# Layer 0: one source-row gather per iteration replaced by a TensorE selection from on-chip node rows, with the loads, splits, semaphores and PSUM regions it needs

A Trainium2 kernel in raw Bass, reviewed for correctness before it was run.

## The reference

~~~python
import numpy as np
import jax
import jax.numpy as jnp
def _softmax(x, axis=-1):
    return jax.nn.softmax(x, axis=axis)
def _gelu(x):
    return jax.nn.gelu(x, approximate=True)
def _silu(x):
    return jax.nn.silu(x)
def _sigmoid(x):
    return jax.nn.sigmoid(x)
def _layernorm(x, axis=-1, eps=1e-05):
    m = jnp.mean(x, axis=axis, keepdims=True)
    v = jnp.var(x, axis=axis, keepdims=True)
    return (x - m) / jnp.sqrt(v + eps)
def _scatter_add(tgt, idx, src, axis=0):
    return tgt.at[idx].add(src)
def _segment_sum(src, seg, n):
    return jax.ops.segment_sum(src, seg, n)
kernel_name = 'mk_gnn_resnorm_d2_gnn_r8_4248de'
def setup_inputs(seed: int=0):
    np.random.seed(seed)
    _w = jnp.asarray
    def _rec_inputs():
        import jax
        import jax.numpy as jnp
        _gk = jax.random.key(seed)
        x = -0.0001006 + 1 * jax.random.normal(jax.random.fold_in(_gk, 1), (12500, 48), jnp.float32)
        src = jax.random.randint(jax.random.fold_in(_gk, 2), (200000,), 0, 12500, jnp.int32)
        dst = jax.random.randint(jax.random.fold_in(_gk, 3), (200000,), 0, 12500, jnp.int32)
        _o = jnp.argsort(dst, stable=True)
        src = src[_o]
        dst = dst[_o]
        edge_attr_32 = 0.000189758 + 1.00013 * jax.random.normal(jax.random.fold_in(_gk, 12), (200000, 32), jnp.float32)
        edge_attr_48 = -4.21973e-05 + 0.999841 * jax.random.normal(jax.random.fold_in(_gk, 13), (200000, 48), jnp.float32)
        return (x, src, dst, edge_attr_32, edge_attr_48)
    x, src, dst, edge_attr_32, edge_attr_48 = _rec_inputs()
    def _L0_gnn_setup():
        import jax, jax.numpy as jnp
        import numpy as np
        N_NODES = 12500
        key = jax.random.key(seed)
        k1, k2, k3, k4, k5, k6 = jax.random.split(key, 6)
        node_dim, edge_dim, hidden = (48, 32, 128)
        E = 200000
        x = jax.random.normal(k1, (N_NODES, node_dim), dtype=jnp.float32)
        edge_index = jax.random.randint(k2, (2, E), 0, N_NODES, dtype=jnp.int64)
        edge_attr = jax.random.normal(k3, (E, edge_dim), dtype=jnp.float32)
        in_dim = 2 * node_dim + edge_dim
        s1 = 1.0 / np.sqrt(in_dim)
        s2 = 1.0 / np.sqrt(hidden)
        W1 = jax.random.uniform(k4, (in_dim, hidden), minval=-s1, maxval=s1, dtype=jnp.float32)
        b1 = jax.random.uniform(k5, (hidden,), minval=-s1, maxval=s1, dtype=jnp.float32)
        W2 = jax.random.uniform(k6, (hidden, node_dim), minval=-s2, maxval=s2, dtype=jnp.float32)
        b2 = jnp.zeros((node_dim,), dtype=jnp.float32)
        return {'x': x, 'edge_index': edge_index, 'edge_attr': edge_attr, 'W1': W1, 'b1': b1, 'W2': W2, 'b2': b2}
    _L0_gnn_all = _L0_gnn_setup()
    _L0_gnn_in = {k: v for k, v in _L0_gnn_all.items() if k in ('W1', 'b1', 'W2', 'b2')}
    del _L0_gnn_all
    def _L1_gnn_setup():
        import jax, jax.numpy as jnp
        import numpy as np
        N_NODES = 12500
        N_EDGES = 200000
        D_FEAT = 48
        key = jax.random.key(seed)
        k1, k2, k3, k4 = jax.random.split(key, 4)
        node_feat = jax.random.normal(k1, (N_NODES, D_FEAT), dtype=jnp.float32)
        edge_feat = jax.random.normal(k2, (N_EDGES, D_FEAT), dtype=jnp.float32)
        src = jax.random.randint(k3, (N_EDGES,), 0, N_NODES, dtype=jnp.int32)
        dst = jax.random.randint(k4, (N_EDGES,), 0, N_NODES, dtype=jnp.int32)
        eps = jnp.zeros((1,), dtype=jnp.float32)
        return {'node_feat': node_feat, 'edge_feat': edge_feat, 'src': src, 'dst': dst, 'eps': eps}
    _L1_gnn_all = _L1_gnn_setup()
    _L1_gnn_in = {k: v for k, v in _L1_gnn_all.items() if k in ('eps',)}
    del _L1_gnn_all
    return {'x': x, 'src': src, 'dst': dst, 'edge_attr_32': edge_attr_32, 'edge_attr_48': edge_attr_48, 'L0_gnn_W1': _L0_gnn_in['W1'], 'L0_gnn_b1': _L0_gnn_in['b1'], 'L0_gnn_W2': _L0_gnn_in['W2'], 'L0_gnn_b2': _L0_gnn_in['b2'], 'L1_gnn_eps': _L1_gnn_in['eps']}
def reference(x, src, dst, edge_attr_32, edge_attr_48, L0_gnn_W1, L0_gnn_b1, L0_gnn_W2, L0_gnn_b2, L1_gnn_eps):
    import jax
    import jax.numpy as jnp
    def _L0_gnn_ref(x, edge_index, edge_attr, W1, b1, W2, b2):
        import jax, jax.numpy as jnp
        import numpy as np
        N_NODES = 12500
        src, dst = (edge_index[0], edge_index[1])
        x_i = x[dst]
        x_j = x[src]
        tmp = jnp.concatenate([x_i, x_j, edge_attr], axis=1)
        h = jax.nn.relu(tmp @ W1 + b1)
        msg = h @ W2 + b2
        out = jax.ops.segment_sum(msg, dst, num_segments=N_NODES)
        return out
    def _L1_gnn_ref(node_feat, edge_feat, src, dst, eps):
        import jax, jax.numpy as jnp
        import numpy as np
        N_NODES = 12500
        N_EDGES = 200000
        D_FEAT = 48
        m = jax.nn.relu(node_feat[src] + edge_feat)
        neigh = jax.ops.segment_sum(m, dst, num_segments=N_NODES)
        return (1.0 + eps[0]) * node_feat + neigh
    edge_index = jnp.stack([src, dst])
    x = _layernorm(x + _L0_gnn_ref(x, edge_index, edge_attr_32, L0_gnn_W1, L0_gnn_b1, L0_gnn_W2, L0_gnn_b2), axis=-1)
    x = _layernorm(x + _L1_gnn_ref(x, edge_attr_48, src, dst, L1_gnn_eps), axis=-1)
    return x
_drawn_inputs = setup_inputs
def setup_inputs(seed=0):
    import zlib
    import numpy as np
    out = dict(_drawn_inputs(seed))
    spreads = {'L0_gnn_b2': (0.0, 0.1)}
    factors = {}
    for name, (base, spread) in spreads.items():
        noise = np.random.default_rng([zlib.crc32(name.encode()), seed]).standard_normal(out[name].shape)
        drawn = base * np.exp(spread * noise) if base else spread * noise
        out[name] = jnp.asarray(drawn.astype(out[name].dtype))
    for name, factor in factors.items():
        out[name] = (out[name] * factor).astype(out[name].dtype)
    return out
~~~

## The kernel before

This version passed the check below.

Parts that the change does not touch are left out, as marked.

~~~python
from contextlib import ExitStack
import concourse.bass as bass
from concourse import mybir
F32 = mybir.dt.float32
F32R = mybir.dt.float32r
I32 = mybir.dt.int32
U32 = mybir.dt.uint32
ALU = mybir.AluOpType
ACT = mybir.ActivationFunctionType
AX = mybir.AxisListType
N = 12500
D = 48
DE = 32
H = 128
E = 200000
P = 128
TILES = 4
GE = P * TILES
UNROLL = 4
WIN = 48
GROUPS = -(-E // GE)
ITERS = -(-GROUPS // UNROLL)
LAST = GROUPS - 1 - (ITERS - 1) * UNROLL
SLOTS = ITERS * UNROLL
EPAD = SLOTS * GE
HALVES = SLOTS // 2
CHUNKS = 10
CN = N // CHUNKS
CB = 10
NP = CN // CB
PAIRS = SLOTS // 2
PARTS = 2
PICKS = 3
HB = CB // 2
PIECES = 2 * CHUNKS
EARLY = CHUNKS - 1
NORM_ITER = ITERS - 1 - 2 * EARLY
ACCW = P * ITERS
XROWS = N + 1
TROWS = -(-(XROWS + P) // P) * P
NORM_EPS = 1e-5
UNITS = [(m, c) for m in range(PICKS) for c in range(CHUNKS)]
FEW = 2
SHARES = {PICKS: (UNITS[0:8], UNITS[8:15], UNITS[15:23], UNITS[23:30]),
          FEW: (UNITS[0:6], UNITS[6:12], UNITS[12:17], UNITS[17:20]), 0: ((), (), (), ())}
ROUND = 1.5 * 2 ** 23
FIRST = 4
SRC_AT = PIECES * HB * D - SLOTS * TILES
assert CHUNKS * NP * CB == N and NP <= P and ACCW >= N and ITERS <= P and CB * D <= GE and WIN + D + DE == P
assert TROWS // P * D <= ACCW and UNROLL * GE <= SRC_AT
assert all(HB * D * (i - NORM_ITER + 1) <= SRC_AT + UNROLL * TILES * i for i in range(NORM_ITER, ITERS))
def build(nc, x, xT, src_tiles, dst_tiles, dst_groups, e32, e48, w1, w2, b1, b2, eps, ident, iota, center, normed,
          src_rows, src_columns, places, earlier, spare, out):
    ctx = ExitStack()
    with ctx:
        def sb(name, shape, dt=F32):
            return ctx.enter_context(nc.sbuf_tensor(name, shape, dt))
        def pb(name, shape, dt=F32):
            return ctx.enter_context(nc.psum_tensor(name, shape, dt))
        def sem(name):
            return ctx.enter_context(nc.semaphore(name))
        def sems(name, n):
            return [sem(f"{name}{k}") for k in range(n)]
        x1_dram = nc.dram_tensor("x1_dram", (N, D), F32, kind="Internal").ap()
        table = [nc.dram_tensor(f"table{n}_dram", (TROWS, D), F32, kind="Internal").ap() for n in range(2)]
# ... lines 66 to 123 left out
        same = sb("same", [P, P])
        same_earlier = sb("same_earlier", [P, P])
        n_earlier = sb("n_earlier", [P, 1])
        to_spare = sb("to_spare", [P, 1])
        target = sb("target", [P, 1], U32)
        addend = sb("addend", [P, D])
        ps_t = [pb(f"ps_t{k}", [P, GE]) for k in range(2)]
        ps_h = [pb(f"ps_h{k}", [H, GE]) for k in range(2)]
        ps_awin = pb("ps_a", [P, H])
        ps_a = ps_awin[0:WIN, :]
        ps_iota = ps_awin[:, 0:WIN]
        ps_m = pb("ps_m", [P, TILES, D])
        ps_sums = pb("ps_sums", [P, WIN])
        ps_s = [ps_sums[0:D, :], ps_sums[P // 2:P // 2 + D, :]]
        ps_nodes = pb("ps_nodes", [P, GE])
        ps_picked = [ps[:, 0:CB * D] for ps in (*ps_h, ps_t[0])]
        ps_place = [ps_t[1][0:NP, 0:P], ps_m[0:NP, :, :].rearrange("p t f -> p (t f)")[:, 0:P]]
        ps_row, ps_merged = ps_t[1][:, 0:P], ps_h[1][:, 0:D]
        s_dst_g = sem("s_dst_g")
        s_dst_t = sem("s_dst_t")
        s_ident = sem("s_ident")
        s_normed = sem("s_normed")
        s_const = sem("s_const")
        s_set = sem("s_set")
        s_table = sem("s_table")
        s_spread = sem("s_spread")
        s_wide = sem("s_wide")
        s_windows = sem("s_windows")
        s_n_wide = sem("s_n_wide")
        s_known = sem("s_known")
        s_prologue = sem("s_prologue")
        s_general = sem("s_general")
        s_passed = sem("s_passed")
        s_xT = sem("s_xT")
        s_x = sem("s_x")
        s_x1 = sem("s_x1")
        s_out = sem("s_out")
        s_iota = sem("s_iota")
        s_first_src = sem("s_first_src")
        s_src = sem("s_src")
        s_listed = sem("s_listed")
        N_CONST = 15
        def layer_sems(n):
            per_slot = {"edges": 2, "window": UNROLL, "rows": UNROLL}
            counts = ("onehot", "awin", "stat", "trans", "edgeT", "pre", "h", "msgp", "sum", "msg", "seg", "acc",
                      "parts", "zeroed", "column", "row", "places", "ten", "picked", "staged", "nodes",
                      "resid", "square", "var", "std", "rstd", "norm")
            return {**{w: sems(f"s{n}_{w}", k) for w, k in per_slot.items()}, **{w: sem(f"s{n}_{w}") for w in counts}}
        def general_sems(n):
            counts = ("zeroed", "table", "idx", "edges", "dst", "rows", "trans", "edgeT", "pre", "h", "msgp", "sum",
                      "msg", "row", "same", "merged", "addend", "added", "step")
            return {w: sem(f"g{n}_{w}") for w in counts}
        S0, S1 = layer_sems(0), layer_sems(1)
        G0, G1 = general_sems(0), general_sems(1)
        block = ctx.enter_context(nc.Block())
        def wait_group(eng, s, i, u, back=0):
            if UNROLL * i + u - back < 0:
                return
            eng.wait_ge(s, i * UNROLL + (u - back + 1))
        def wait_count(eng, s, h, per, n):
            if isinstance(h, int) and per * h + n <= 0:
# ... lines 185 to 187 left out
            body(0)
            with eng.Fori(1, count) as i:
                body(i)
        def chunk_of(i):
            late = i - NORM_ITER
            return divmod(late, 2) if 0 <= late < 2 * EARLY else None
        def layer(body, tail):
            for g in range(GROUPS + tail):
                i, u = divmod(g, UNROLL)
                body(i, u, chunk_of(i), chunk_of(i - 1))
        def picks_of(j):
            return 0 if j >= ITERS else PICKS if j <= NORM_ITER else FEW
        def picks_to(j, m):
            return sum(picks_of(k) for k in range(j)) + m + 1
        def is_group(i, u):
            return 0 <= i * UNROLL + u < GROUPS
        def number(piece, after=0):
            return piece[0] * 2 + (piece[1] + after)
        def gathered(S, i, u):
            return TILES - 1 if S is S1 and u < picks_of(i) else TILES
        def landed(S, i, u):
            return 16 * sum(gathered(S, k, u) for k in range(i + 1))
        def groups_of(i):
            return range(LAST + 1 if last_iteration(i) else UNROLL)
        def first_iteration(i):
            return isinstance(i, int) and i == 0
        def last_iteration(i):
            return isinstance(i, int) and i == ITERS - 1
        def first_nodes(eng, held, name, i):
            fresh = [eng.alloc_register(f"{name}{i}_{u}") for u in range(UNROLL)]
            eng.load(fresh, base_row[0:1, i * UNROLL:(i + 1) * UNROLL])
            values = [eng.snap(r, donate=True).with_bounds(min_val=0, max_val=N - WIN) for r in fresh]
# ... lines 220 to 223 left out
        def by_width(eng, general, windowed):
# ... lines 225 to 228 left out
            with eng.Else():
                windowed()
        def one(t, piece):
            return t[:, bass.ds(number(piece), 1)]
        def nodes_in_psum(piece):
            bank = ps_t[0] if piece == (EARLY, 1) else ps_nodes
            return bank[0:NP, 0:HB * D].unsqueeze(1)
        def chunks_of(nodes):
            return nodes.rearrange("p (c h) n -> p c (h n)", h=2)
        def by_chunk(sums):
            return sums[0:D, 0:N].rearrange("d (c n) -> d c n", c=CHUNKS)
        def by_node(dram):
            return dram.rearrange("(c p k) f -> p c (k f)", c=CHUNKS, p=NP)
        def store_chunk(sp, n, c):
            S, dram, nodes, done = ((S0, x1_dram, feats, s_x1), (S1, out, resid, s_out))[n]
            sp.wait_ge(S["norm"], number((c, 1), 1))
            sp.dma_start(by_node(dram)[:, bass.ds(c, 1)], chunks_of(nodes)[:, bass.ds(c, 1)]).then_inc(done, 16)
        @block.sync
        def _(sp):
            def load_e32(done, half, slot):
                sp.dma_start(edge[:, slot:slot + 2, :, 2 * D:P].rearrange("p g t f -> p (g t) f"),
                             e32[bass.ds(half, 1), :, :].rearrange("a p (t f) -> (a p) t f", f=DE)).then_inc(done, 16)
            def load_e48(done, half, slot):
                sp.dma_start(e48_sb[:, slot:slot + 2, :, :].rearrange("p g t f -> p (g t f)"),
                             e48[bass.ds(half, 1), :, :].rearrange("a p n -> (a p) n")).then_inc(done, 16)
            first = FIRST * UNROLL * TILES
            sp.dma_start(src_all[:, 0:first], src_tiles[:, 0:first]).then_inc(s_first_src, 16)
            sp.dma_start(dst_g, dst_groups).then_inc(s_dst_g, 16)
            sp.dma_start(dst_t, dst_tiles).then_inc(s_dst_t, 16)
            held = []
            def loads0(i, c):
                starts = first_nodes(sp, held, "first", i)
                for u in groups_of(i):
                    if u % 2 == 0:
                        wait_group(sp, S0["trans"], i, u + 1, back=UNROLL)
                        load_e32(S0["edges"][u // 2], i * 2 + u // 2, u)
                    else:
                        wait_group(sp, S0["awin"], i, u, back=UNROLL)
                    sp.dma_start(x_win[:, u, :], xT[:, bass.ds(starts[u], WIN)]).then_inc(S0["window"][u], 16)
                if c is not None:
                    store_chunk(sp, 0, c)
            def loads1(i, c):
                for h in range(2):
                    wait_group(sp, S1["sum"], i, 2 * h + 1, back=UNROLL)
                    load_e48(S1["edges"][h], i * 2 + h, 2 * h)
                if first_iteration(i):
                    store_chunk(sp, 0, EARLY)
                if c is not None:
                    store_chunk(sp, 1, c)
            def loads_and_stores(loads):
                for i in range(1, ITERS):
                    stored = i - NORM_ITER - 3
                    loads(i, stored // 2 if stored >= 0 and stored % 2 == 0 else None)
            def windowed():
# ... lines 283 to 294 left out
                store_chunk(sp, 1, EARLY)
                sp.wait_ge(s_x1, 16 * CHUNKS)
                sp.wait_ge(s_out, 16 * CHUNKS)
            def general_layer(G, n):
                def loads(h):
# ... lines 300 to 373 left out
        def _(act):
            act.dma_start(ident_sb[:, :], ident).then_inc(s_ident, 16)
            act.dma_start(normed_sb[:, :], normed).then_inc(s_normed, 16)
            for dst, src in ((iota_sb[:, :], iota), (w1_dst[:, :], w1[0:D, :]), (w2_sb[:, :], w2), (b1_sb[:, :], b1),
                             (places_sb[:, :], places), (b2_sb[:, :], b2.to_broadcast([P, D])), (res_scale[:, :], eps.to_broadcast([P, 1])),
                             (center_sb[:, :], center), (w_full[:, :], w1), (earlier_sb[:, :], earlier),
                             (spare_sb[:, :], spare)):
                act.dma_start(dst, src).then_inc(s_const, 16)
            for u in range(UNROLL):
                act.dma_start(w_edge[D:P, u, :], w1[D:P, :]).then_inc(s_const, 16)
            act.wait_ge(s_const, 16 * N_CONST)
            def squares(S, slot, centred):
                nc.scalar.activation(square[:, slot:slot + 1, :], centred, ACT.Square).then_inc(S["square"], 1)
            def deviations(S, c):
                act.wait_ge(S["var"], number(c, 1))
                nc.scalar.activation(one(std, c), one(var, c), ACT.Sqrt, bias=norm_eps[0:NP, :], scale=1.0 / D).then_inc(S["std"], 1)
            def squares_of_sums(n, S, c):
                act.wait_ge(S["resid" if n else "nodes"], number(c, 1))
                squares(S, c[1], one(resid, c) if n else nodes_in_psum(c))
            def stage(S, i, c):
                act.wait_ge(S["acc"], i * UNROLL)
                nc.scalar.activation(staged[:, :].unsqueeze(1), by_chunk(acc)[:, bass.ds(c, 1), :], ACT.Copy).then_inc(S["staged"], 1)
            def steps0(i, u, c, before):
                if is_group(i, u):
                    wait_group(act, S0["trans"], i, u)
                    nc.scalar.activation(edgeT[:, u % 2, :], ps_t[u % 2][:, :], ACT.Copy).then_inc(S0["edgeT"], 1)
                    wait_group(act, S0["awin"], i, u)
                    nc.scalar.activation(w_edge[0:WIN, u, :], ps_a[:, :], ACT.Copy).then_inc(S0["stat"], 1)
                if before is not None and u == 1:
                    squares_of_sums(0, S0, before)
                if before is not None and u == 2:
                    deviations(S0, before)
                if is_group(i, u - 1):
                    v = (u - 1) % UNROLL
                    wait_group(act, S0["pre"], i, u, back=1)
                    nc.scalar.activation(hT[:, v % 2, :], ps_h[v % 2][:, :], ACT.Relu, bias=b1_sb[:, :]).then_inc(S0["h"], 1)
                if c is not None and c[1] == 0 and u == 3:
                    stage(S0, i, c[0])
            def place_column(j, m):
                if j == 1:
                    act.wait_ge(S1["row"], m + 1)
                nc.scalar.activation(place_col[:, m:m + 1], col_place[:, bass.ds(j * UNROLL + m, 1)], ACT.Copy).then_inc(S1["column"], 1)
            def steps1(i, u, c, before):
                j, m = (i + 1 + u // 2, (u + 2) % UNROLL)
                if m < picks_of(j):
                    place_column(j, m)
                if before is not None and u == 1:
                    squares_of_sums(1, S1, before)
                if is_group(i, u):
                    wait_group(act, S1["sum"], i, u)
                    nc.scalar.activation(msg[:, u, :, :], pre1[:, u, :, :], ACT.Relu).then_inc(S1["msg"], 1)
                if c is not None and c[1] == 0 and u == 2:
                    stage(S1, i, c[0])
                if before is not None and u == 2:
                    deviations(S1, before)
            def windowed():
                for n, S, steps, tail in ((0, S0, steps0, 1), (1, S1, steps1, 0)):
                    layer(steps, tail)
                    if n == 0:
                        nc.scalar.activation(ps_iota, iota_sb[:, :], ACT.Copy).then_inc(s_iota, 1)
                    for h in range(2):
                        squares_of_sums(n, S, (EARLY, h))
                    for h in range(2):
                        deviations(S, (EARLY, h))
                    if n == 0:
                        act.wait_ge(s_listed, 1)
                        for m in range(PICKS):
                            place_column(0, m)
                        for m in range(PICKS - 1):
                            place_column(1, m)
            def norm(S):
                for m in range(PIECES + 1):
                    if m < PIECES:
                        if m >= 2:
                            act.wait_ge(S["var"], m - 1)
                        act.wait_ge(S["resid"], m + 1)
                        squares(S, m % 2, one(resid, divmod(m, 2)))
                    if m >= 1:
                        deviations(S, divmod(m - 1, 2))
            def general_steps0(h):
                for u in range(2):
                    wait_count(act, G0["trans"], h, 2, u + 1)
                    nc.scalar.activation(edgeT[:, 0, :], ps_t[0][:, :], ACT.Copy).then_inc(G0["edgeT"], 1)
                    wait_count(act, G0["pre"], h, 2, u + 1)
                    nc.scalar.activation(hT[:, 0, :], ps_h[0][:, :], ACT.Relu, bias=b1_sb[:, :]).then_inc(G0["h"], 1)
            def general_steps1(h):
                for u in range(2):
                    wait_count(act, G1["sum"], h, 2, u + 1)
                    nc.scalar.activation(msg[:, 0, :, :], pre1[:, 0, :, :], ACT.Relu).then_inc(G1["msg"], 1)
            def general():
                peeled(act, general_steps0, HALVES)
                norm(S0)
                peeled(act, general_steps1, HALVES)
                norm(S1)
            act.wait_ge(s_set, 1)
            nc.scalar.activation(root_eps[:, :], norm_eps[:, :], ACT.Sqrt).then_inc(s_table, 1)
            act.wait_ge(s_table, 1)
            by_width(act, general, windowed)
        @block.tensor
        def _(pe):
# ... lines 474 to 477 left out
            pe.wait_ge(s_wide, 1)
            nc.tensor.matmul(ps_t[1][:, 0:UNROLL], lhsT=ones[:, :], rhs=wide[:, :], start=True, stop=True).then_inc(s_n_wide, 1)
            pe.wait_ge(s_ident, 16)
            pe.wait_ge(s_const, 16 * N_CONST)
            def sum_messages(S, i, u, back):
                v = (u - back) % UNROLL
                sums = ps_s[v % 2 if S is S1 else 0]
                if S is S1:
                    wait_group(pe, S["acc"], i, u, back=back + 2)
                wait_group(pe, S["msg"], i, u, back=back)
                for t in range(TILES):
                    last = nc.tensor.matmul(sums, lhsT=msg[:, v, t, :], rhs=edge[:, v, t, 0:WIN],
                                            start=(t == 0), stop=(t == TILES - 1))
                last.then_inc(S["seg"], 1)
            def output_layer(i, u, back):
                v = (u - back) % UNROLL
                wait_group(pe, S0["h"], i, u, back=back)
                for t in range(TILES):
                    last = nc.tensor.matmul(ps_m[:, t, :], lhsT=hT[:, v % 2, t * P:(t + 1) * P], rhs=w2_sb[:, :],
                                            start=True, stop=True)
                last.then_inc(S0["msgp"], 1)
            def steps0(i, u, c, before):
                if is_group(i, u):
                    if u % 2 == 0:
                        pe.wait_ge(S0["edges"][u // 2], i * 16 + 16)
                    wait_group(pe, S0["onehot"], i, u)
                    pe.wait_ge(S0["rows"][u], i * (16 * TILES) + 16 * TILES)
                    for t in range(TILES):
                        if t == TILES - 1:
                            pe.wait_ge(S0["window"][u], i * 16 + 16)
                        last = nc.tensor.transpose(ps_t[u % 2][:, t * P:(t + 1) * P], edge[:, u, t, :], ident_sb[:, :])
                    last.then_inc(S0["trans"], 1)
                    wait_group(pe, S0["stat"], i, u, back=1)
                    nc.tensor.matmul(ps_a[:, :], lhsT=x_win[:, u, :], rhs=w1_dst[:, :], start=True, stop=True).then_inc(S0["awin"], 1)
                if is_group(i, u - 3):
                    sum_messages(S0, i, u, 3)
                if is_group(i, u - 2):
                    output_layer(i, u, 2)
                if is_group(i, u - 1):
                    v = (u - 1) % UNROLL
                    wait_group(pe, S0["stat"], i, u, back=1)
                    nc.tensor.matmul(ps_h[v % 2][:, :], lhsT=w_edge[:, v, :], rhs=edgeT[:, v % 2, :], start=True, stop=True).then_inc(S0["pre"], 1)
                if before is not None and u == 0:
                    pe.wait_ge(S0["staged"], before[0] + 1)
                    if before != (0, 0):
                        pe.wait_ge(S0["norm"], number(before))
                    to_nodes(S0, staged[:, :], before)
            def sum_last_messages(i, u):
                if is_group(i, u - 1):
                    sum_messages(S1, i, u, 1)
            def steps1(i, u, c, before):
                sum_last_messages(i, u)
                if is_group(i, u):
                    j, m = (i + 1 + u // 2, (u + 2) % UNROLL)
                    if m < picks_of(j):
# ... lines 533 to 537 left out
            def place_row(j, m):
                if m == 2:
                    pe.wait_ge(S1["places"], picks_to(j, 0))
                elif j > 0:
                    pe.wait_ge(S1["places"], picks_to(j - 1, 2 if m == 0 and picks_of(j - 1) > 2 else m))
                pe.wait_ge(S1["column"], picks_to(j, m))
                nc.tensor.transpose(ps_place[m % 2], place_col[:, m:m + 1].to_broadcast([P, NP]), ident_sb[:, :]).then_inc(S1["row"], 1)
            def pick_rows(j, units):
                for m, c in units:
                    if c == 0 and (j == 0 or m == 1 or picks_of(j) < PICKS):
                        pe.wait_ge(S1["places"], picks_to(j, m))
                    for part in range(PARTS):
                        last = nc.tensor.matmul(ps_picked[m], lhsT=at_place[:, m, c, :], rhs=x1_parts[:, c, part, :],
                                                start=(c == 0 and part == 0), stop=(c == CHUNKS - 1 and part == PARTS - 1))
                    if c == CHUNKS - 1:
                        last.then_inc(S1["ten"], 1)
            def to_nodes(S, sums, c):
                for k in range(HB):
                    first = c[1] * HB + k
                    last = nc.tensor.matmul(nodes_in_psum(c)[:, 0, k * D:(k + 1) * D], lhsT=sums[:, first:first + (NP - 1) * CB + 1:CB],
                                            rhs=center_sb[:, :], start=True, stop=True)
                last.then_inc(S["nodes"], 1)
            def last_to_nodes(S):
                pe.wait_ge(S["acc"], GROUPS)
                for h in range(2):
                    to_nodes(S, acc[0:D, EARLY * CN:N], (EARLY, h))
            def windowed():
                layer(steps0, 3)
                last_to_nodes(S0)
                for m in range(PICKS):
                    place_row(0, m)
                pe.wait_ge(S0["parts"], PARTS * PIECES)
                pick_rows(0, UNITS[0:10])
                place_row(1, 0)
                pick_rows(0, UNITS[10:20])
                place_row(1, 1)
                pick_rows(0, UNITS[20:30])
                layer(steps1, 1)
                last_to_nodes(S1)
            def merge_tiles(G, h, u):
                for t in range(TILES):
                    n = u * TILES + t
                    wait_count(pe, G["dst"], h, 2, u + 1)
                    wait_count(pe, G["same"], h, 2 * TILES, n)
                    nc.tensor.transpose(ps_row, dst_f[:, t:t + 1].to_broadcast([P, P]), ident_sb[:, :]).then_inc(G["row"], 1)
                    wait_count(pe, G["addend"], h, 2 * TILES, n)
                    wait_count(pe, G["msg"], h, 2, u + 1)
                    wait_count(pe, G["same"], h, 2 * TILES, n + 1)
                    nc.tensor.matmul(ps_merged, lhsT=same[:, :], rhs=msg[:, 0, t, :], start=True, stop=True).then_inc(G["merged"], 1)
            def general_steps0(h):
                for u in range(2):
                    pe.wait_ge(G0["edges"], h * 16 + 16)
                    wait_count(pe, G0["rows"], h, 64 * TILES, (u + 1) * 32 * TILES)
                    for t in range(TILES):
                        last = nc.tensor.transpose(ps_t[0][:, t * P:(t + 1) * P], edge[:, u, t, :], ident_sb[:, :])
                    last.then_inc(G0["trans"], 1)
                    wait_count(pe, G0["edgeT"], h, 2, u + 1)
                    nc.tensor.matmul(ps_h[0][:, :], lhsT=w_full[:, :], rhs=edgeT[:, 0, :], start=True, stop=True).then_inc(G0["pre"], 1)
                    wait_count(pe, G0["h"], h, 2, u + 1)
                    for t in range(TILES):
                        last = nc.tensor.matmul(ps_m[:, t, :], lhsT=hT[:, 0, t * P:(t + 1) * P], rhs=w2_sb[:, :], start=True, stop=True)
                    last.then_inc(G0["msgp"], 1)
                    merge_tiles(G0, h, u)
            def general_steps1(h):
# ... lines 602 to 609 left out
        def _(dve):
# ... lines 611 to 644 left out
            def list_places(step):
# ... lines 646 to 655 left out
                else:
                    nc.vector.tensor_tensor(col_rest[:, :], col_rest[:, :], src_col, ALU.add).then_inc(s_listed, 1)
            def onehots(S, i, u, numbers):
                nc.vector.tensor_tensor(edge[:, (u + 1) % UNROLL, :, 0:WIN], numbers.unsqueeze(1).to_broadcast([P, TILES, WIN]),
                                        rel[:, bass.ds(i * UNROLL + (u + 1), 1), :].rearrange("p g t -> p (g t)").unsqueeze(2)
                                        .to_broadcast([P, TILES, WIN]), ALU.is_equal).then_inc(S["onehot"], 1)
            starts, held = [], []
            def accumulate(S, i, u, back):
                if (u - back) % UNROLL == 0:
                    starts[:] = first_nodes(dve, held, S["acc"].name, i + (u - back) // UNROLL)
                first = starts[(u - back) % UNROLL]
                if S is S1:
                    wait_group(dve, S["acc"], i, u, back=back + 1)
                wait_group(dve, S["seg"], i, u, back=back)
                nc.vector.tensor_tensor(acc[0:D, bass.ds(first, WIN)], acc[0:D, bass.ds(first, WIN)],
                                        ps_s[(u - back) % 2 if S is S1 else 0], ALU.add).then_inc(S["acc"], 1)
            def add_b2(done, slot):
                nc.vector.tensor_tensor(msg[:, slot, :, :], ps_m[:, :, :], b2_sb[:, :].unsqueeze(1).to_broadcast([P, TILES, D]),
                                        ALU.add).then_inc(done, 1)
            def offset_messages(i, u, back):
                wait_group(dve, S0["msgp"], i, u, back=back)
                add_b2(S0["msg"], (u - back) % UNROLL)
            def zero_sums(read, c, pieces=1):
                dve.wait_ge(read, c * pieces + pieces)
                nc.vector.tensor_copy(by_chunk(acc)[:, bass.ds(c, 1), :], zeros[:, :].unsqueeze(1).to_broadcast([D, 1, CN])).then_inc(S0["zeroed"], 1)
            def steps0(i, u, c, before):
                if (i, u) == (0, 3):
                    dve.wait_ge(s_xT, 16 * CHUNKS)
                if is_group(i, u - 3):
                    accumulate(S0, i, u, 3)
                if i == FIRST:
                    list_places(u)
                if is_group(i, u + 1):
                    onehots(S0, i, u, iota_sb[:, :])
                if is_group(i, u - 2):
                    offset_messages(i, u, 2)
                if c is not None and c[1] == 1 and u == 3:
                    zero_sums(S0["staged"], c[0])
                if before is not None and u == 1:
                    sum_squares(S0, before)
                if before is not None and u == 3:
                    divide(S0, before, in_psum(before), feats)
                    split(before)
            def find_places(j, m):
                dve.wait_ge(S1["row"], picks_to(j, m))
                nc.vector.tensor_tensor(at_place[:, m, :, :], ps_place[m % 2].unsqueeze(1).to_broadcast([NP, CHUNKS, P]),
                                        places_sb[:, :].unsqueeze(2).to_broadcast([NP, CHUNKS, P]), ALU.is_equal).then_inc(S1["places"], 1)
            def select_rows(j, m):
                dve.wait_ge(S1["ten"], picks_to(j, m))
                if j + m > 0:
                    dve.wait_ge(S1["picked"], 2 * picks_to(j, m) - 2)
                nc.vector.scalar_tensor_tensor(picked[:, :, :].rearrange("p f k -> p k f"),
                                               iota_sb[:, 0:CB].unsqueeze(2).to_broadcast([P, CB, D]),
                                               col_rest[:, bass.ds(j * UNROLL + m, 1)], ps_picked[m].rearrange("p (k f) -> p k f", f=D),
                                               ALU.is_equal, ALU.mult).then_inc(S1["picked"], 1)
                dve.wait_ge(S1["picked"], 2 * picks_to(j, m) - 1)
                nc.vector.tensor_reduce(edge[:, m, TILES - 1, D:2 * D], picked[:, :, :], AX.X, ALU.add).then_inc(S1["picked"], 1)
            def steps1(i, u, c, before):
                if is_group(i, u):
                    if u < picks_of(i):
                        dve.wait_ge(S1["picked"], 2 * picks_to(i, u))
                    if u % 2 == 0:
                        dve.wait_ge(S1["edges"][u // 2], i * 16 + 16)
                    dve.wait_ge(S1["rows"][u], landed(S1, i, u))
                    nc.vector.tensor_tensor(pre1[:, u, :, :], edge[:, u, :, D:2 * D], e48_sb[:, u, :, :], ALU.add).then_inc(S1["sum"], 1)
                if is_group(i, u + 1):
                    onehots(S1, i, u, ps_iota)
# ... lines 723 to 741 left out
            def add_residual(S, c):
                dve.wait_ge(S["nodes"], number(c, 1))
                nc.vector.scalar_tensor_tensor(one(resid, c), one(feats, c), res_scale[0:NP, :], nodes_in_psum(c),
                                               ALU.mult, ALU.add).then_inc(S["resid"], 1)
            def sum_squares(S, c):
                dve.wait_ge(S["square"], number(c, 1))
                nc.vector.tensor_reduce(flat(one(var, c)), as_nodes(square[:, c[1]:c[1] + 1, :]), AX.X, ALU.add).then_inc(S["var"], 1)
            def divide(S, c, centred, nodes):
                dve.wait_ge(S["std"], number(c, 1))
                nc.vector.reciprocal(one(rstd, c), one(std, c)).then_inc(S["rstd"], 1)
                dve.wait_ge(S["rstd"], number(c, 1))
                nc.vector.tensor_tensor(as_nodes(one(nodes, c)), centred, over_features(one(rstd, c)), ALU.mult).then_inc(S["norm"], 1)
            def in_psum(c):
                return as_nodes(nodes_in_psum(c))
            def in_resid(c):
                return as_nodes(one(resid, c))
            def split(c):
                x1, done = one(feats, c), S0["parts"]
                part = [x1_parts[:, bass.ds(c[0], 1), a, c[1] * HB * D:(c[1] + 1) * HB * D] for a in range(PARTS)]
                dve.wait_ge(S0["norm"], number(c, 1))
                nc.vector.tensor_scalar(part[0], x1, 0.0, None, ALU.add).then_inc(done, 1)
                dve.wait_ge(done, number(c) * PARTS + 1)
                nc.vector.tensor_tensor(part[1], x1, part[0].bitcast(F32), ALU.subtract).then_inc(done, 1)
            def windowed():
                onehots(S0, 0, -1, iota_sb[:, :])
                layer(steps0, 3)
                dve.wait_ge(s_iota, 1)
                onehots(S1, 0, -1, ps_iota)
                for h in range(2):
                    sum_squares(S0, (EARLY, h))
                for h in range(2):
                    divide(S0, (EARLY, h), in_psum((EARLY, h)), feats)
                find_places(0, 0)
                for h in range(2):
                    split((EARLY, h))
                find_places(0, 1)
                find_places(0, 2)
                zero_sums(S0["nodes"], EARLY, 2)
                select_rows(0, 0)
                find_places(1, 0)
                dve.wait_ge(S0["zeroed"], CHUNKS)
                layer(steps1, 2)
                dve.wait_ge(S1["ten"], picks_to(ITERS, -1))
                dve.wait_ge(S1["places"], picks_to(ITERS, -1))
                for h in range(2):
                    add_residual(S1, (EARLY, h))
                for h in range(2):
# ... lines 789 to 791 left out
            def general_layer(G, S, n, link):
                per_half = [0]
                def steps(h):
# ... lines 795 to 799 left out
                    for u in range(2):
                        dst_of = dst_t[:, bass.ds(h * (2 * TILES) + u * TILES, TILES)]
                        if n == 0:
                            step(nc.vector.tensor_scalar(dst_idx[:, :], dst_of, 0.0, None, ALU.add))
                        nc.vector.tensor_scalar(dst_f[:, :], dst_of, 0.0, None, ALU.add).then_inc(G["dst"], 1)
                        if n == 0:
                            wait_count(dve, G["msgp"], h, 2, u + 1)
# ... lines 807 to 852 left out
def kernel(**inputs):
# ... lines 854 to 870 left out
    arrays = {
# ... lines 872 to 884 left out
        "iota": np.tile(np.arange(WIN, dtype=np.float32), (P, 1)),
# ... lines 886 to 894 left out
    args = [nc.dram_tensor(k, a.shape, mybir.dt.from_np(a.dtype), kind="ExternalInput").ap() for k, a in arrays.items()]
    out = nc.dram_tensor("out", (N, D), F32, kind="ExternalOutput").ap()
# ... lines 897 to 899 left out
~~~

## The change

The kernel already replaces some indirect gathers of layer 1 with a one-hot selection on TensorE from a two-part copy of the node rows. This change does the same in layer 0 for tile 3 of slot 0 in iterations 9 to 80. SyncE loads x into `feats` by chunks during iterations 1 to 5, and VectorE splits it into `x1_parts` during iterations 2 to 6. The place column, its transpose, the one-hot, the selecting matmuls and the final reduction are then pipelined two iterations ahead, using `ps_nodes` and the spare columns of the `ps_sums` bank before normalisation needs them.

~~~diff
--- before.py
+++ after.py
@@ -42,8 +42,10 @@
 UNITS = [(m, c) for m in range(PICKS) for c in range(CHUNKS)]
 FEW = 2
 SHARES = {PICKS: (UNITS[0:8], UNITS[8:15], UNITS[15:23], UNITS[23:30]),
           FEW: (UNITS[0:6], UNITS[6:12], UNITS[12:17], UNITS[17:20]), 0: ((), (), (), ())}
+EARLY_SHARES = (range(4, 7), range(7, 10), (), range(0, 4))
+FIRST_PICK, LAST_PICK = 9, NORM_ITER + 1
 ROUND = 1.5 * 2 ** 23
 FIRST = 4
 SRC_AT = PIECES * HB * D - SLOTS * TILES
 assert CHUNKS * NP * CB == N and NP <= P and ACCW >= N and ITERS <= P and CB * D <= GE and WIN + D + DE == P
@@ -132,11 +134,13 @@
         ps_awin = pb("ps_a", [P, H])
         ps_a = ps_awin[0:WIN, :]
         ps_iota = ps_awin[:, 0:WIN]
         ps_m = pb("ps_m", [P, TILES, D])
-        ps_sums = pb("ps_sums", [P, WIN])
-        ps_s = [ps_sums[0:D, :], ps_sums[P // 2:P // 2 + D, :]]
+        ps_sums = pb("ps_sums", [P, WIN + P])
+        ps_s = [ps_sums[0:D, 0:WIN], ps_sums[P // 2:P // 2 + D, 0:WIN]]
+        ps_early_place = ps_sums[0:NP, WIN:WIN + P]
         ps_nodes = pb("ps_nodes", [P, GE])
+        ps_early = ps_nodes[:, 0:CB * D]
         ps_picked = [ps[:, 0:CB * D] for ps in (*ps_h, ps_t[0])]
         ps_place = [ps_t[1][0:NP, 0:P], ps_m[0:NP, :, :].rearrange("p t f -> p (t f)")[:, 0:P]]
         ps_row, ps_merged = ps_t[1][:, 0:P], ps_h[1][:, 0:D]
         s_dst_g = sem("s_dst_g")
@@ -161,8 +165,9 @@
         s_iota = sem("s_iota")
         s_first_src = sem("s_first_src")
         s_src = sem("s_src")
         s_listed = sem("s_listed")
+        s_rows_x = sem("s_rows_x")
         N_CONST = 15
         def layer_sems(n):
             per_slot = {"edges": 2, "window": UNROLL, "rows": UNROLL}
             counts = ("onehot", "awin", "stat", "trans", "edgeT", "pre", "h", "msgp", "sum", "msg", "seg", "acc",
@@ -196,16 +201,21 @@
                 i, u = divmod(g, UNROLL)
                 body(i, u, chunk_of(i), chunk_of(i - 1))
         def picks_of(j):
             return 0 if j >= ITERS else PICKS if j <= NORM_ITER else FEW
+        def picks_early(j):
+            return FIRST_PICK <= j <= LAST_PICK
+        def early_to(j):
+            return j - FIRST_PICK + 1
         def picks_to(j, m):
             return sum(picks_of(k) for k in range(j)) + m + 1
         def is_group(i, u):
             return 0 <= i * UNROLL + u < GROUPS
         def number(piece, after=0):
             return piece[0] * 2 + (piece[1] + after)
         def gathered(S, i, u):
-            return TILES - 1 if S is S1 and u < picks_of(i) else TILES
+            picked_there = u < picks_of(i) if S is S1 else u == 0 and picks_early(i)
+            return TILES - 1 if picked_there else TILES
         def landed(S, i, u):
             return 16 * sum(gathered(S, k, u) for k in range(i + 1))
         def groups_of(i):
             return range(LAST + 1 if last_iteration(i) else UNROLL)
@@ -264,8 +274,11 @@
                         load_e32(S0["edges"][u // 2], i * 2 + u // 2, u)
                     else:
                         wait_group(sp, S0["awin"], i, u, back=UNROLL)
                     sp.dma_start(x_win[:, u, :], xT[:, bass.ds(starts[u], WIN)]).then_inc(S0["window"][u], 16)
+                if 1 <= i <= CHUNKS // 2:
+                    for k in (2 * i - 2, 2 * i - 1):
+                        sp.dma_start(chunks_of(feats)[:, k:k + 1], by_node(x[0:N, :])[:, k:k + 1]).then_inc(s_rows_x, 16)
                 if c is not None:
                     store_chunk(sp, 0, c)
             def loads1(i, c):
                 for h in range(2):
@@ -408,8 +421,13 @@
                     wait_group(act, S0["pre"], i, u, back=1)
                     nc.scalar.activation(hT[:, v % 2, :], ps_h[v % 2][:, :], ACT.Relu, bias=b1_sb[:, :]).then_inc(S0["h"], 1)
                 if c is not None and c[1] == 0 and u == 3:
                     stage(S0, i, c[0])
+                if u == 1 and picks_early(i + 2):
+                    if i + 2 == FIRST_PICK:
+                        act.wait_ge(s_listed, 1)
+                    nc.scalar.activation(place_col[:, 0:1], col_place[:, (i + 2) * UNROLL:(i + 2) * UNROLL + 1],
+                                         ACT.Copy).then_inc(S0["column"], 1)
             def place_column(j, m):
                 if j == 1:
                     act.wait_ge(S1["row"], m + 1)
                 nc.scalar.activation(place_col[:, m:m + 1], col_place[:, bass.ds(j * UNROLL + m, 1)], ACT.Copy).then_inc(S1["column"], 1)
@@ -435,9 +453,8 @@
                         squares_of_sums(n, S, (EARLY, h))
                     for h in range(2):
                         deviations(S, (EARLY, h))
                     if n == 0:
-                        act.wait_ge(s_listed, 1)
                         for m in range(PICKS):
                             place_column(0, m)
                         for m in range(PICKS - 1):
                             place_column(1, m)
@@ -495,29 +512,51 @@
                 for t in range(TILES):
                     last = nc.tensor.matmul(ps_m[:, t, :], lhsT=hT[:, v % 2, t * P:(t + 1) * P], rhs=w2_sb[:, :],
                                             start=True, stop=True)
                 last.then_inc(S0["msgp"], 1)
+            def early_row(i, u):
+                wait_group(pe, S0["msg"], i, u, back=3)
+                pe.wait_ge(S0["column"], early_to(i + 2))
+                nc.tensor.transpose(ps_early_place, place_col[:, 0:1].to_broadcast([P, NP]), ident_sb[:, :]).then_inc(S0["row"], 1)
+            def pick_early(j, chunks):
+                for c in chunks:
+                    if c == 0:
+                        if j == FIRST_PICK:
+                            pe.wait_ge(S0["parts"], PARTS * PIECES)
+                        else:
+                            pe.wait_ge(S0["picked"], 2 * early_to(j - 1) - 1)
+                        pe.wait_ge(S0["places"], early_to(j))
+                    for part in range(PARTS):
+                        last = nc.tensor.matmul(ps_early, lhsT=at_place[:, 0, c, :], rhs=x1_parts[:, c, part, :],
+                                                start=(c == 0 and part == 0), stop=(c == CHUNKS - 1 and part == PARTS - 1))
+                    if c == CHUNKS - 1:
+                        last.then_inc(S0["ten"], 1)
             def steps0(i, u, c, before):
                 if is_group(i, u):
                     if u % 2 == 0:
                         pe.wait_ge(S0["edges"][u // 2], i * 16 + 16)
                     wait_group(pe, S0["onehot"], i, u)
-                    pe.wait_ge(S0["rows"][u], i * (16 * TILES) + 16 * TILES)
+                    pe.wait_ge(S0["rows"][u], landed(S0, i, u))
                     for t in range(TILES):
                         if t == TILES - 1:
                             pe.wait_ge(S0["window"][u], i * 16 + 16)
                         last = nc.tensor.transpose(ps_t[u % 2][:, t * P:(t + 1) * P], edge[:, u, t, :], ident_sb[:, :])
                     last.then_inc(S0["trans"], 1)
                     wait_group(pe, S0["stat"], i, u, back=1)
                     nc.tensor.matmul(ps_a[:, :], lhsT=x_win[:, u, :], rhs=w1_dst[:, :], start=True, stop=True).then_inc(S0["awin"], 1)
+                if u == 2 and picks_early(i + 2):
+                    early_row(i, u)
                 if is_group(i, u - 3):
                     sum_messages(S0, i, u, 3)
                 if is_group(i, u - 2):
                     output_layer(i, u, 2)
                 if is_group(i, u - 1):
                     v = (u - 1) % UNROLL
                     wait_group(pe, S0["stat"], i, u, back=1)
                     nc.tensor.matmul(ps_h[v % 2][:, :], lhsT=w_edge[:, v, :], rhs=edgeT[:, v % 2, :], start=True, stop=True).then_inc(S0["pre"], 1)
+                early = i + (2 if u == 3 else 1)
+                if picks_early(early):
+                    pick_early(early, EARLY_SHARES[u])
                 if before is not None and u == 0:
                     pe.wait_ge(S0["staged"], before[0] + 1)
                     if before != (0, 0):
                         pe.wait_ge(S0["norm"], number(before))
@@ -565,9 +604,9 @@
                 layer(steps0, 3)
                 last_to_nodes(S0)
                 for m in range(PICKS):
                     place_row(0, m)
-                pe.wait_ge(S0["parts"], PARTS * PIECES)
+                pe.wait_ge(S0["parts"], 2 * PARTS * PIECES)
                 pick_rows(0, UNITS[0:10])
                 place_row(1, 0)
                 pick_rows(0, UNITS[10:20])
                 place_row(1, 1)
@@ -677,8 +716,24 @@
                 add_b2(S0["msg"], (u - back) % UNROLL)
             def zero_sums(read, c, pieces=1):
                 dve.wait_ge(read, c * pieces + pieces)
                 nc.vector.tensor_copy(by_chunk(acc)[:, bass.ds(c, 1), :], zeros[:, :].unsqueeze(1).to_broadcast([D, 1, CN])).then_inc(S0["zeroed"], 1)
+            def find_early(j):
+                dve.wait_ge(S0["row"], early_to(j))
+                if j > FIRST_PICK:
+                    dve.wait_ge(S0["ten"], early_to(j - 1))
+                nc.vector.tensor_tensor(at_place[:, 0, :, :], ps_early_place.unsqueeze(1).to_broadcast([NP, CHUNKS, P]),
+                                        places_sb[:, :].unsqueeze(2).to_broadcast([NP, CHUNKS, P]), ALU.is_equal).then_inc(S0["places"], 1)
+            def select_early(j):
+                dve.wait_ge(S0["ten"], early_to(j))
+                if j > FIRST_PICK:
+                    dve.wait_ge(S0["picked"], 2 * early_to(j) - 2)
+                nc.vector.scalar_tensor_tensor(picked[:, :, :].rearrange("p f k -> p k f"),
+                                               iota_sb[:, 0:CB].unsqueeze(2).to_broadcast([P, CB, D]),
+                                               col_rest[:, j * UNROLL:j * UNROLL + 1], ps_early.rearrange("p (k f) -> p k f", f=D),
+                                               ALU.is_equal, ALU.mult).then_inc(S0["picked"], 1)
+                dve.wait_ge(S0["picked"], 2 * early_to(j) - 1)
+                nc.vector.tensor_reduce(edge[:, 0, TILES - 1, D:2 * D], picked[:, :, :], AX.X, ALU.add).then_inc(S0["picked"], 1)
             def steps0(i, u, c, before):
                 if (i, u) == (0, 3):
                     dve.wait_ge(s_xT, 16 * CHUNKS)
                 if is_group(i, u - 3):
@@ -686,17 +741,25 @@
                 if i == FIRST:
                     list_places(u)
                 if is_group(i, u + 1):
                     onehots(S0, i, u, iota_sb[:, :])
+                if u == 2 and picks_early(i + 2):
+                    find_early(i + 2)
                 if is_group(i, u - 2):
                     offset_messages(i, u, 2)
+                if u == 2 and picks_early(i + 1):
+                    select_early(i + 1)
+                if 2 <= i < 2 + PIECES // UNROLL:
+                    piece = divmod((i - 2) * UNROLL + u, 2)
+                    dve.wait_ge(s_rows_x, 16 * (piece[0] + 1))
+                    split(piece, 0)
                 if c is not None and c[1] == 1 and u == 3:
                     zero_sums(S0["staged"], c[0])
                 if before is not None and u == 1:
                     sum_squares(S0, before)
                 if before is not None and u == 3:
                     divide(S0, before, in_psum(before), feats)
-                    split(before)
+                    split(before, PIECES)
             def find_places(j, m):
                 dve.wait_ge(S1["row"], picks_to(j, m))
                 nc.vector.tensor_tensor(at_place[:, m, :, :], ps_place[m % 2].unsqueeze(1).to_broadcast([NP, CHUNKS, P]),
                                         places_sb[:, :].unsqueeze(2).to_broadcast([NP, CHUNKS, P]), ALU.is_equal).then_inc(S1["places"], 1)
@@ -754,14 +817,15 @@
             def in_psum(c):
                 return as_nodes(nodes_in_psum(c))
             def in_resid(c):
                 return as_nodes(one(resid, c))
-            def split(c):
+            def split(c, done_before):
                 x1, done = one(feats, c), S0["parts"]
                 part = [x1_parts[:, bass.ds(c[0], 1), a, c[1] * HB * D:(c[1] + 1) * HB * D] for a in range(PARTS)]
-                dve.wait_ge(S0["norm"], number(c, 1))
+                if done_before:
+                    dve.wait_ge(S0["norm"], number(c, 1))
                 nc.vector.tensor_scalar(part[0], x1, 0.0, None, ALU.add).then_inc(done, 1)
-                dve.wait_ge(done, number(c) * PARTS + 1)
+                dve.wait_ge(done, (done_before + number(c)) * PARTS + 1)
                 nc.vector.tensor_tensor(part[1], x1, part[0].bitcast(F32), ALU.subtract).then_inc(done, 1)
             def windowed():
                 onehots(S0, 0, -1, iota_sb[:, :])
                 layer(steps0, 3)
@@ -772,9 +836,9 @@
                 for h in range(2):
                     divide(S0, (EARLY, h), in_psum((EARLY, h)), feats)
                 find_places(0, 0)
                 for h in range(2):
-                    split((EARLY, h))
+                    split((EARLY, h), PIECES)
                 find_places(0, 1)
                 find_places(0, 2)
                 zero_sums(S0["nodes"], EARLY, 2)
                 select_rows(0, 0)
~~~

## The check

The check is the build for the chip, then a run in the instruction-level simulator with its race detector on. The run must end, and the outputs must be finite and agree with the reference within bounds. The ways it can end:

A. it passes
B. a data race: two accesses to the same memory (SBUF, PSUM or DRAM) that nothing orders, a PSUM bank conflict among them
C. a semaphore race: a wait that different increments can meet, or an increment or clear that is not ordered with a wait and can change what the wait sees
D. deadlock or hang: instructions wait on each other for ever, whether the build finds the cycle, the simulator stops, or the run times out
E. NaN or inf turns up in an output or on the way
F. wrong values: finite, but they differ from the reference by more than the check allows
G. a read of memory that was never written or still holds another tile's data, or an access out of bounds
H. the build refuses the kernel: no space, an operand or instruction that the hardware rules do not allow, or a check of the builder such as low-precision accumulation
I. the chip stops the program with an error

## The review, before the run

Sizes: GROUPS 391, ITERS 98, NORM_ITER 79, PIECES 20. Early picks cover j = 9..80.

**`ps_sums` bank (now 704 bytes per partition, still one bank).** PE writes `ps_early_place` in `early_row` at (i,2), after `wait_group(pe, S0["msg"], i, u, back=3)`. That message comes from VectorE step (i,1), after its accumulate of group (i-1,2), so no VectorE read of the bank is open. `find_early` comes after the accumulate at (i,2), which waits for `seg` of (i-1,3). PE's next sum needs `msg` of (i,0), which VectorE issues after `find_early`. No collision. The transpose does not fall inside a four-matmul accumulation group. A later `start` clears only bits, so the place data survives.

**`ps_nodes` / `ps_early`.** Chunks 0-3 run at (j-2,3), 4-6 at (j-1,0), 7-9 at (j-1,1). `select_early(j)` waits for `ten`. The next group's first matmul waits for `2 * early_to(j - 1) - 1`, the end of the instruction that reads the bank. `to_nodes` at (80,0) has no norm wait, but PE has already waited for onehot (80,0), issued after `select_early(80)`. Safe.

**`at_place`, `place_col`, `picked`.** `find_early(j)` waits for `ten` of j-1. ACT rewrites `place_col` after waiting for a later transpose. `picked` has same-engine waits at 2n-2 and 2n-1. `col_rest` is ordered through `s_listed`, column, row, places and ten. Safe.

**`edge[:, 0, TILES - 1, D:2 * D]`.** The write follows `offset_messages` of (i,0), hence the transpose of (i,0). The reader waits for onehot (i+1,0), later on the same VectorE queue. `landed(S0, i, u)` matches `gathered`, provided the omitted GpSimd loop uses `gathered` for both layers; its S argument suggests so.

**`S0["parts"]`.** 40 after the x splits, 80 after the x1 splits. The waits of 40, of 80 and of `(done_before + number(c)) * PARTS + 1` agree. The x1 splits start at (80,3), after `ten` of 80. Safe.

**Cyclic waits.** Column at ACT (i,1), row at PE (i,2), places and select at VectorE (i,2), first picks at PE (i,3). Each waits on earlier steps only, so no cycle.

**Shapes and numerics.** Each `feats` chunk load is the store's pattern reversed, [125, 1, 480]. The selection instructions are those of layer 1. Whether `feats` shares bytes with another tensor is not shown. The `SRC_AT` assert fits `resid`, since `src_all` is still needed in layer 1.

**`s_rows_x`: least trust.** SyncE issues two loads per iteration with nothing between them: `for k in (2 * i - 2, 2 * i - 1): sp.dma_start(...).then_inc(s_rows_x, 16)`. VectorE waits for a prefix of the stream: `dve.wait_ge(s_rows_x, 16 * (piece[0] + 1))`.

At (2,0) it waits for 16 while loads 0 and 1, worth 32, may both be in flight. Load 1 alone, or a mix of both loads' partial increments, can reach 16 before chunk 0 is complete. `split((0, 0), 0)` would then read `feats` under a DMA write.

At (2,2) the wait is for 32. SyncE's iteration-2 loads need only `awin` of (1,3), so loads 2 and 3 can already be adding to the count. The same repeats up to chunk 8. Only the last value, 160, is unambiguous.

The Trainium skill's page "DMA: Bandwidth & Descriptors" says that one queue does not make DMAs complete in order, and that each in-flight slot needs its own semaphore. Elsewhere the visible windowed code keeps to this. `window`, `rows` and `edges` have a semaphore per slot, and `s_xT`, `s_const` and `s_x1` are waited for only at their full totals. Nothing closes this suspicion. It survives only if the detector treats one SyncE queue as completing in order.

Chances: A 25%, B 10%, C 56%, D 2%, E 1%, F 2%, G 2%, H 1%, I 1%.

Forecast: C.

## The result

The version failed with a semaphore race.

~~~text
SemaphoreRace: DVE (I-37899) waits for semaphore $123 s_rows_x >= 16, which can be met by SP (I-219) (incremented it to 16) and also by SP (I-241) (incremented it to 64): on hardware the wait may pass after either.
~~~

## The repair

A later version passed the same check. Against the failing version:

~~~diff
--- before.py
+++ after.py
@@ -38,19 +38,20 @@
 ACCW = P * ITERS
 XROWS = N + 1
 TROWS = -(-(XROWS + P) // P) * P
 NORM_EPS = 1e-5
 UNITS = [(m, c) for m in range(PICKS) for c in range(CHUNKS)]
 FEW = 2
 SHARES = {PICKS: (UNITS[0:8], UNITS[8:15], UNITS[15:23], UNITS[23:30]),
           FEW: (UNITS[0:6], UNITS[6:12], UNITS[12:17], UNITS[17:20]), 0: ((), (), (), ())}
 EARLY_SHARES = (range(4, 7), range(7, 10), (), range(0, 4))
-FIRST_PICK, LAST_PICK = 9, NORM_ITER + 1
+SPLIT_X = 4
+FIRST_PICK, LAST_PICK = SPLIT_X + PIECES // UNROLL + 2, NORM_ITER + 1
 ROUND = 1.5 * 2 ** 23
 FIRST = 4
 SRC_AT = PIECES * HB * D - SLOTS * TILES
 assert CHUNKS * NP * CB == N and NP <= P and ACCW >= N and ITERS <= P and CB * D <= GE and WIN + D + DE == P
 assert TROWS // P * D <= ACCW and UNROLL * GE <= SRC_AT
 assert all(HB * D * (i - NORM_ITER + 1) <= SRC_AT + UNROLL * TILES * i for i in range(NORM_ITER, ITERS))
 def build(nc, x, xT, src_tiles, dst_tiles, dst_groups, e32, e48, w1, w2, b1, b2, eps, ident, iota, center, normed,
           src_rows, src_columns, places, earlier, spare, out):
     ctx = ExitStack()
@@ -269,20 +270,20 @@
             def loads0(i, c):
                 starts = first_nodes(sp, held, "first", i)
                 for u in groups_of(i):
                     if u % 2 == 0:
                         wait_group(sp, S0["trans"], i, u + 1, back=UNROLL)
                         load_e32(S0["edges"][u // 2], i * 2 + u // 2, u)
                     else:
                         wait_group(sp, S0["awin"], i, u, back=UNROLL)
                     sp.dma_start(x_win[:, u, :], xT[:, bass.ds(starts[u], WIN)]).then_inc(S0["window"][u], 16)
-                if 1 <= i <= CHUNKS // 2:
-                    for k in (2 * i - 2, 2 * i - 1):
+                if i in (2, 3):
+                    for k in range(CHUNKS // 2 * (i - 2), CHUNKS // 2 * (i - 1)):
                         sp.dma_start(chunks_of(feats)[:, k:k + 1], by_node(x[0:N, :])[:, k:k + 1]).then_inc(s_rows_x, 16)
                 if c is not None:
                     store_chunk(sp, 0, c)
             def loads1(i, c):
                 for h in range(2):
                     wait_group(sp, S1["sum"], i, 2 * h + 1, back=UNROLL)
                     load_e48(S1["edges"][h], i * 2 + h, 2 * h)
                 if first_iteration(i):
                     store_chunk(sp, 0, EARLY)
@@ -742,22 +743,21 @@
                     list_places(u)
                 if is_group(i, u + 1):
                     onehots(S0, i, u, iota_sb[:, :])
                 if u == 2 and picks_early(i + 2):
                     find_early(i + 2)
                 if is_group(i, u - 2):
                     offset_messages(i, u, 2)
                 if u == 2 and picks_early(i + 1):
                     select_early(i + 1)
-                if 2 <= i < 2 + PIECES // UNROLL:
-                    piece = divmod((i - 2) * UNROLL + u, 2)
-                    dve.wait_ge(s_rows_x, 16 * (piece[0] + 1))
-                    split(piece, 0)
+                if SPLIT_X <= i < SPLIT_X + PIECES // UNROLL:
+                    dve.wait_ge(s_rows_x, 16 * CHUNKS)
+                    split(divmod((i - SPLIT_X) * UNROLL + u, 2), 0)
                 if c is not None and c[1] == 1 and u == 3:
                     zero_sums(S0["staged"], c[0])
                 if before is not None and u == 1:
                     sum_squares(S0, before)
                 if before is not None and u == 3:
                     divide(S0, before, in_psum(before), feats)
                     split(before, PIECES)
             def find_places(j, m):
                 dve.wait_ge(S1["row"], picks_to(j, m))
~~~

## Which parts matter

Each of these was run through the same check:

- only the part of the repair at lines 47 to 47 (from `FIRST_PICK, LAST_PICK = 9, NORM_ITER + 1`) of the failing version: failed with a semaphore race, as before
- only the part of the repair at lines 278 to 279 (from `if 1 <= i <= CHUNKS // 2:`) of the failing version: failed with a semaphore race, as before
- the repair without its part at lines 278 to 279 (from `if 1 <= i <= CHUNKS // 2:`) of the failing version: deadlocked ("DeadlockException: Deadlock detected! / simulate(): machine quiescent with 19 timeline(s) still parked — deadlock: /   core 0 I-13198: parked on SemWait { wait: SyncWait { sync_type: semaphore, id: 137, ant_name: Some("s0_trans"), wait_mode: sem_ge_imm, wait_value: Some(19), wait_reg: None }, receive_overhead_ns: 8 }")
- the repair without its part at lines 751 to 754 (from `if 2 <= i < 2 + PIECES // UNROLL:`) of the failing version: failed with a semaphore race, as before

## Why

**The fault.** SyncE adds all ten chunk loads to one semaphore. Loads0 has `if 1 <= i <= CHUNKS // 2:` and, for two values of k per trip, `.then_inc(s_rows_x, 16)`. VectorE waits for prefixes of that total with `dve.wait_ge(s_rows_x, 16 * (piece[0] + 1))`. Steps (2,0) and (2,1) wait for 16, steps (2,2) and (2,3) for 32, and so on up to 160.

**How the 64 arises.** Trip 1 issues k = 0, 1 and trip 2 issues k = 2, 3.
- SyncE's trip 2 waits at most for `trans` and `awin` 8, which is group (1,3). VectorE issues that one-hot at step (1,2), before it reaches the wait for 16. So all four loads can be in flight at that wait, worth 64.
- Trip 3 waits, at u = 2, for `trans` 12 + (3 - 4 + 1) = 12, which is group (2,3). That one-hot comes at VectorE step (2,2), after both waits for 16. The fifth load is therefore ordered behind them.

This gives the tool's pair exactly: "incremented it to 16" is the first load and "incremented it to 64" is the fourth, which is k = 3 if increments are counted in issue order. No line orders the four loads, so 16 does not say that chunk 0 has landed.

**The repair.** The cure is `dve.wait_ge(s_rows_x, 16 * CHUNKS)`. Ten loads of 16 add up to 160 and nothing else increments the semaphore, so 160 means that all have landed. That orders the reads and does not merely quiet the checker. Without this part the race stays. The loads part alone and the constants part alone also leave it.

**The loads part** (`if i in (2, 3):`) does not touch the race, but the full wait placed in trip 4 needs it. The run without it deadlocked. In code order:
1. VectorE step (4,0) issues the one-hot of (4,1), count 18, then waits for 160.
2. VectorE step (4,1) would issue the one-hot of (4,2).
3. PE step (4,2) needs that one-hot for its transposes, which raise `trans` to 19.
4. SyncE trip 5 waits at u = 2 for `trans` 20, and only after that issues k = 8, 9.

The count stops at 128. VectorE waits for SyncE's last two loads, SyncE for PE's transposes, and PE for VectorE's one-hot. The reported wait for `s0_trans` at 19 is one of the parked timelines. With trips 2 and 3 the last SyncE wait is for 12, whose one-hot comes at VectorE step (2,2), before (4,0).

**The constants part** sets `SPLIT_X` and moves `FIRST_PICK` from 9 to 11. Splits now end in trip 8. With 9, PE step (7,3) would wait for 40 `parts` while VectorE, needing PE's step (8,0), stops at 32. That deadlock is counted from the code, not run.

**Not settled.** The message does not say whether the flagged wait is the one at (2,0) or (2,1), nor do the runs show which engine was parked at 19. Ten semaphores, one per chunk, should also cure the race (not run). So should the old loads with `SPLIT_X` = 5 (not run).

## On a chip

It can do harm: the wait may pass on other loads' increments, and `split` would then put bytes of `feats` that had not landed into `x1_parts`, which layer 0's selected rows come from. This rests on the Trainium skill's page "DMA: Bandwidth & Descriptors", which reports stale data on trn2 when two DMAs in flight shared one semaphore. No chip run of this kernel is shown, so how often it would strike is unknown.

## The review in hindsight

The review was right. The deciding step was to set `.then_inc(s_rows_x, 16)` on consecutive loads against a wait for a prefix, and to note that "Only the last value, 160, is unambiguous". It also saw that the older code waits for shared totals or gives each slot its own semaphore.

One count was short. For the wait at (2,0) it says "loads 0 and 1, worth 32, may both be in flight" and brings in loads 2 and 3 only for the wait at (2,2). SyncE's trip 2 is held by nothing later than group (1,3), so four loads worth 64 can already be counted at a wait for 16, as the tool reported.

The 25% left for a pass hung on the detector treating one SyncE queue as completing in order. The result shows that it does not.

## What to carry to other kernels

When several DMAs in flight increment one semaphore, a wait for less than the total of all that may be in flight identifies none of them, even when one engine issued them in order. Wait for the full total or give each load its own semaphore. After raising a wait to the total, trace what the issuing engine waits for before its last load: here the same wait with the loads left in place deadlocked.
